# A change to a kernel

A Trainium2 kernel in raw Bass. Each change is traced through the code before it is run; then its result is given, and at the end why.

## The inputs

From the reference program:

~~~python
kernel_name = 'mk_recurrent_d1_jaxref_r8_84aeb4'
_drawn_inputs = setup_inputs
def setup_inputs(seed: int=0):
    np.random.seed(seed)
    _w = jnp.asarray
    def _L0_attn_setup():
        import jax, jax.numpy as jnp
        import numpy as np
        H = 512
        D = 1024
        N = 16
        K = 4
        R = 32
        BATCH = 1
        L = 256
        EPS = 1e-06
        def _rmsnorm(x, w):
            return x * jax.lax.rsqrt(jnp.mean(x * x, axis=-1, keepdims=True) + EPS) * w
        key = jax.random.key(seed)
        ks = jax.random.split(key, 10)
        s = 0.02
        return {'hidden_states': jax.random.normal(ks[0], (BATCH, L, H), jnp.float32), 'W_in': jax.random.normal(ks[1], (2 * D, H), jnp.float32) * s, 'conv_w': jax.random.normal(ks[2], (D, K), jnp.float32) * s, 'conv_b': jax.random.normal(ks[3], (D,), jnp.float32) * s, 'Wx': jax.random.normal(ks[4], (R + 2 * N, D), jnp.float32) * s, 'dt_ln_w': jnp.ones((R,), jnp.float32), 'b_ln_w': jnp.ones((N,), jnp.float32), 'c_ln_w': jnp.ones((N,), jnp.float32), 'Wdt': jax.random.normal(ks[5], (D, R), jnp.float32) * s, 'dt_bias': jax.random.normal(ks[6], (D,), jnp.float32) * s, 'A': -jnp.exp(jax.random.normal(ks[7], (D, N), jnp.float32) * 0.5), 'D_param': jnp.ones((D,), jnp.float32), 'W_out': jax.random.normal(ks[8], (H, D), jnp.float32) * s}
    _L0_attn_in = _L0_attn_setup()
    def _L0_ffn_setup():
        import jax, jax.numpy as jnp
        import numpy as np
        HIDDEN = 512
        INTER = 1376
        key = jax.random.key(seed)
        k0, k1, k2, k3 = jax.random.split(key, 4)
        scale_h = 1.0 / np.sqrt(HIDDEN)
        scale_i = 1.0 / np.sqrt(INTER)
        return {'x': jax.random.normal(k0, (4, 32, HIDDEN), dtype=jnp.float32), 'w_gate': jax.random.normal(k1, (INTER, HIDDEN), dtype=jnp.float32) * scale_h, 'w_up': jax.random.normal(k2, (INTER, HIDDEN), dtype=jnp.float32) * scale_h, 'w_down': jax.random.normal(k3, (HIDDEN, INTER), dtype=jnp.float32) * scale_i}
    _L0_ffn_in = _L0_ffn_setup()
    _d = {'L0_attn_hidden_states': _L0_attn_in['hidden_states'], 'L0_attn_W_in': _L0_attn_in['W_in'], 'L0_attn_conv_w': _L0_attn_in['conv_w'], 'L0_attn_conv_b': _L0_attn_in['conv_b'], 'L0_attn_Wx': _L0_attn_in['Wx'], 'L0_attn_dt_ln_w': _L0_attn_in['dt_ln_w'], 'L0_attn_b_ln_w': _L0_attn_in['b_ln_w'], 'L0_attn_c_ln_w': _L0_attn_in['c_ln_w'], 'L0_attn_Wdt': _L0_attn_in['Wdt'], 'L0_attn_dt_bias': _L0_attn_in['dt_bias'], 'L0_attn_A': _L0_attn_in['A'], 'L0_attn_D_param': _L0_attn_in['D_param'], 'L0_attn_W_out': _L0_attn_in['W_out'], 'L0_ffn_w_gate': _L0_ffn_in['w_gate'], 'L0_ffn_w_up': _L0_ffn_in['w_up'], 'L0_ffn_w_down': _L0_ffn_in['w_down']}
    _x0 = _d['L0_attn_hidden_states']
    _d['L0_attn_hidden_states'] = jax.random.normal(jax.random.fold_in(jax.random.key(seed), 1), (4, 512, 512), dtype=_x0.dtype)
    del _x0
    return _d
def setup_inputs(seed=0):
    import zlib
    import numpy as np
    out = dict(_drawn_inputs(seed))
    spreads = {'L0_attn_dt_ln_w': (1.0, 0.2),
     'L0_attn_b_ln_w': (1.0, 0.2),
     'L0_attn_c_ln_w': (1.0, 0.2),
     'L0_attn_D_param': (1.0, 0.2)}
    factors = {}
    for name, (base, spread) in spreads.items():
        noise = np.random.default_rng([zlib.crc32(name.encode()), seed]).standard_normal(out[name].shape)
        drawn = base * np.exp(spread * noise) if base else spread * noise
        out[name] = jnp.asarray(drawn.astype(out[name].dtype))
    for name, factor in factors.items():
        out[name] = (out[name] * factor).astype(out[name].dtype)
    return out
~~~

## The kernel

This version passes the check below. Parts that the changes do not touch are left out, as marked.

~~~python
import numpy as np
import concourse.bass as bass
from concourse import mybir
from concourse.alu_op_type import AluOpType as ALU
from contextlib import ExitStack
NB, T, H, D, N, R, KC, I = 4, 512, 512, 1024, 16, 32, 4, 1376
P = 128
KH, KD, KI, TC = H // P, D // P, -(-I // P), T // P
HF = 2
JH = KD // HF
JQ = 2
QH = JH // JQ
UNITS = N * HF
F = R + 2 * N
LN_EPS, RMS_EPS = 1e-5, 1e-6
W_RING, HI_RING, B_RING, S_RING, LOG_RING = 2, 2, 2, 3, 6
G = R + 1
FN = F + 1
E_OUT, E_GATE, E_FFN, E_U, E_DOWN = 0, KD // 2, KD, KD + KI, KD + KI + KD // 2
N_OUT, N_DOWN = KD // 2, -(-KI // 2)
ENTRIES = E_DOWN + N_DOWN
SPLITS = E_DOWN - E_GATE
AT_OUT, AT_GATE, AT_FFN = 0, KD // 2, KD
AT_XT = AT_FFN + KI
AT_U = AT_XT + 1
AT_DOWN = AT_U + KD // 2
AT_SSM, AT_DTT = AT_DOWN + 3, UNITS - 1
AT_LN = AT_FFN + 2
ENTRY_AT = ([(AT_OUT + e, E_OUT + e) for e in range(KD // 2)] + [(AT_GATE + e, E_GATE + e) for e in range(KD // 2)]
            + [(AT_FFN + e, E_FFN + e) for e in range(KI)] + [(AT_U + e, E_U + e) for e in range(KD // 2)]
            + [(AT_DOWN + e, E_DOWN + e) for e in range(ENTRIES - E_DOWN)])
SPLIT_AT = {**{AT_GATE + e: E_GATE + e for e in range(KD // 2 + KI)}, **{AT_U + e - (e < HI_RING): E_U + e for e in range(KD // 2)}}
def build(nc, x, w_ring, w_x, w_dt, conv_w, conv_b, a_par, d_par, ln_w, ident_d, out):
    fp32 = mybir.dt.float32
    fp32r = mybir.dt.float32r
    ACT = mybir.ActivationFunctionType
    AX = mybir.AxisListType
    ctx = ExitStack()
    with ctx:
        def sb(name, shape, dtype=fp32):
            return ctx.enter_context(nc.sbuf_tensor("sb_" + name, shape, dtype))
        def ps(name):
            return ctx.enter_context(nc.psum_tensor(name, [P, T], fp32))
        def sem(name):
            return ctx.enter_context(nc.semaphore(name))
        wx = sb("wx", [P, KD, F])
# ... lines 47 to 59 left out
        un = sb("un", [P, KD, T])
        u = sb("u", [P, KD, T])
        delta = sb("delta", [P, KD, T])
        v = sb("v", [P, KD, T])
        sgate = sb("sgate", [P, KD, T])
        ssm = sb("ssm", [P, TC, F])
        nrm = sb("nrm", [P, TC, FN])
# ... lines 67 to 73 left out
        gffn = sb("gffn", [P, TC, H])
        S = sb("S", [P, KI, T])
# ... lines 76 to 80 left out
        xres = S[:, 0:TC, :]
        o = S[:, TC:2 * TC, :]
        log_r = [S[:, TC + r, :] for r in range(LOG_RING)]
        pj = [ps(f"pj{i}") for i in range(4)]
        aux = [ps(f"aux{i}") for i in range(2)]
        hT = [ps(f"hT{i}") for i in range(2)]
        xT_bank = [aux[0], aux[1], pj[2], pj[3]]
        yb_bank = [hT[0], hT[1], aux[0], aux[1]]
        u_bank = [pj[j % 4] for j in range(6)] + aux
        gate_bank = aux + pj + aux
        b_dram = nc.dram_tensor("b_rows", [N, T], fp32, kind="Internal").ap()
        const_in = sem("const_in")
        init_done = sem("init_done")
        half_done = sem("half_done")
# ... lines 95 to 106 left out
        u_ps = sem("u_ps")
        tap0_done = sem("tap0_done")
        tap_done = sem("tap_done")
        th_done = sem("th_done")
        th1_done = sem("th1_done")
        u_done = sem("u_done")
        ssm_ps = sem("ssm_ps")
        sq_done = sem("sq_done")
# ... lines 115 to 125 left out
        sp_done = sem("sp_done")
        del_done = sem("del_done")
# ... lines 128 to 136 left out
        sg_done = sem("sg_done")
# ... lines 138 to 149 left out
        og_done = sem("og_done")
        o_done = sem("o_done")
# ... lines 152 to 154 left out
        N_CONST = 16 * (len(consts) + 1)
        SU = UNITS * QH
        def loaded(b, k, no_u=False):
            a_seq = len(range(k % W_RING, ENTRIES, W_RING))
            u_seq = len([e for e in range(E_U, E_DOWN) if e % W_RING == k % W_RING])
            return 16 * (b * a_seq + k // W_RING + 1 - (u_seq if no_u else 0))
        def split(b, k):
            return KD // 2 + b * SPLITS + k - E_GATE + 1
        def wait_used(eng, b, k, first):
            if k < E_GATE and first or E_GATE <= k < E_DOWN:
                eng.wait_ge(lo_done, split(b, k) if k >= E_GATE else k + 1)
            elif k < E_GATE:
                eng.wait_ge(out_used, (b - 1) * N_OUT + k + 1)
            else:
                eng.wait_ge(dn_used, b * N_DOWN + k - E_DOWN + 1)
        def sequences(eng, body):
            body(0, True, False)
            with eng.Fori(1, NB - 1) as b:
                body(b, False, False)
            body(NB - 1, False, True)
        def rows(dram, b):
            return dram[bass.ds(b, 1), :, :].rearrange("o (c p) h -> p (o c) h", p=P)
        block = ctx.enter_context(nc.Block())
        @block.sync
        def _(sp):
            def load(k, source):
                sp.dma_start(ring[:, k % W_RING], w_ring[source]).then_inc(w_in[k % W_RING], 16)
            def b_rows(c):
                sp.wait_ge(dtT_done, c + 1)
                sp.dma_start(b_dram, dtB[G:G + N, :]).then_inc(b_out, 16)
                sp.wait_ge(b_out, (c + 1) * 16)
                for n in range(B_RING):
                    sp.dma_start(bb[:, n, :], b_dram[n, :].partition_broadcast(P)).then_inc(b_in[n], 16)
            sp.dma_start(xt, rows(x, 0)).then_inc(x_in, 16)
            for dst, src in consts:
                sp.dma_start(dst[:], src).then_inc(const_in, 16)
            sp.dma_start(lnw[:, :], ln_w.partition_broadcast(P)).then_inc(const_in, 16)
            for e in range(KD // 2):
                if e >= W_RING:
                    sp.wait_ge(lo_done, e - W_RING + 1)
                load(e, E_U + e)
            b_rows(0)
            def sequence(b, first, last):
                entry_at = dict(ENTRY_AT)
                for i in range(UNITS):
                    k = entry_at.get(i)
                    if k is not None and not (last and E_U <= k < E_DOWN) and not (first and k + W_RING < E_GATE):
                        nxt = k + W_RING
                        while last and E_U <= nxt < E_DOWN:
                            nxt += W_RING
                        if nxt < ENTRIES:
                            wait_used(sp, b, k, first)
                            load(nxt, nxt)
                    if i % HF == HF - 1 and i // HF + B_RING < N:
                        m = i // HF + B_RING
                        sp.wait_ge(dBu_done, b * SU + (i + 1) * QH)
                        sp.dma_start(bb[:, m % B_RING, :], b_dram[m, :].partition_broadcast(P)).then_inc(b_in[m % B_RING], 16)
                for k in range(ENTRIES - W_RING, ENTRIES):
                    wait_used(sp, b, k, first)
                    load(k % W_RING, E_OUT + k % W_RING)
                sp.dma_start(xres, rows(x, b)).then_inc(xr_in, 16)
                if not last:
                    b_rows(b + 1)
            sequences(sp, sequence)
            for k in range(W_RING, N_OUT):
                wait_used(sp, NB, k - W_RING, False)
                load(k, E_OUT + k)
            sp.wait_ge(o_done, NB * TC)
            sp.dma_start(rows(out, NB - 1), o).then_inc(out_dma, 16)
            sp.wait_ge(out_dma, NB * 16)
        @block.scalar
        def _(act):
# ... lines 227 to 229 left out
            def round_x(c):
                for k in range(KH):
                    act.wait_ge(xT_ps, c * KH + k + 1)
                    nc.scalar.copy(x_hi[:, k, :], xT_bank[k][:, :]).then_inc(xh_done, 1)
            def round_w(slot, k):
                nc.scalar.copy(w_hi[:, (k - E_GATE) % HI_RING], ring[:, slot]).then_inc(hi_done, 1)
# ... lines 236 to 247 left out
            def round_first(e):
                act.wait_ge(w_in[e % W_RING], 16 * (e // W_RING + 1))
                if e >= HI_RING:
                    act.wait_ge(u_ps, 2 * (e - HI_RING + 1))
                round_w(e % W_RING, E_U + e)
            def first_tap(c, j):
                act.wait_ge(u_ps, c * KD + j + 1)
                nc.scalar.activation(un[:, j, :], u_bank[j][:, :], ACT.Identity, bias=cb[:, j:j + 1],
                                     scale=cw[:, j, KC - 1:KC]).then_inc(tap0_done, 1)
            def conv_tanh(c, j):
                act.wait_ge(tap_done, (c * KD + j + 1) * (KC - 1))
                if j >= TC:
                    act.wait_ge(u_done, c * KD + j - TC + 1)
                nc.scalar.activation(gffn[:, j % TC, :], un[:, j, :], ACT.Tanh).then_inc(th_done, 1)
            def conv_plus1(c, j):
                act.wait_ge(th_done, c * KD + j + 1)
                nc.scalar.activation(gffn[:, j % TC, :], gffn[:, j % TC, :], ACT.Copy, bias=1.0).then_inc(th1_done, 1)
            def squares(c):
                act.wait_ge(ssm_ps, c + 1)
                p_ssm = aux[0][:, 0:TC * F].rearrange("p (c f) -> p c f", f=F)
                nc.scalar.copy(ssm[:, :, :], p_ssm).then_inc(sq_done, 1)
                nc.scalar.activation(nrm[:, :, 0:R], p_ssm[:, :, 0:R], ACT.Square).then_inc(sq_done, 1)
                nc.scalar.activation(nrm[:, :, G:FN], p_ssm[:, :, R:F], ACT.Square).then_inc(sq_done, 1)
            def hand_dt(c):
                act.wait_ge(dtT_ps, c + 1)
                if not (isinstance(c, int) and c == 0):
                    act.wait_ge(dBu_done, c * SU)
                nc.scalar.copy(dtB[:, :], aux[1][0:G + N, :]).then_inc(dtT_done, 1)
                nc.scalar.preload_act_table_set("natural_log_exp_and_others")
            def softplus(c, p):
                pair = (2 * p, 2 * p + 1)
                k = c * 3 * KD + 6 * p
                for j in pair:
                    act.wait_ge(z_ps, c * KD + j + 1)
                    if j >= LOG_RING:
                        act.wait_ge(del_done, c * KD + j - LOG_RING + 1)
                    nc.scalar.activation(log_r[j % LOG_RING], pj[j % 4][:, :], ACT.Abs).then_inc(sp_done, 1)
                for j in pair:
                    act.wait_ge(sp_done, k + j % 2 + 1)
                    nc.scalar.activation(log_r[j % LOG_RING], log_r[j % LOG_RING], ACT.Exp, scale=-1.0).then_inc(sp_done, 1)
                for j in pair:
                    act.wait_ge(sp_done, k + j % 2 + 3)
                    nc.scalar.activation(log_r[j % LOG_RING], log_r[j % LOG_RING], ACT.Ln, bias=1.0).then_inc(sp_done, 1)
            for e in range(HI_RING):
                round_first(e)
# ... lines 293 to 297 left out
                        round_first(j // 2 + HI_RING)
                if j > 0:
                    conv_tanh(0, j - 1)
            squares(0)
            hand_dt(0)
            def sequence(b, first, last):
                def decay(i, q):
                    n, hf, s = i // HF, i % HF, i * QH + q
                    if n == 0:
                        act.wait_ge(del_done, b * KD + hf * JH + (q + 1) * JQ)
                    if s >= S_RING:
                        act.wait_ge(scan_done, b * SU + s - S_RING + 1)
                    for e in range(JQ):
                        j = hf * JH + q * JQ + e
                        done = nc.scalar.activation(dA[:, s % S_RING, e, 1:T], delta[:, j, 1:T], ACT.Exp,
                                                    scale=apar[:, j, n:n + 1])
                    done.then_inc(dA_done, 1)
                def side(i):
                    if i in (AT_GATE + 1, AT_GATE + 2):
                        if i == AT_GATE + 1 and not first:
                            act.wait_ge(out_used, b * N_OUT)
                        for j in range(*((0, JH) if i == AT_GATE + 1 else (JH, KD))):
                            nc.scalar.activation(u[:, j, :], un[:, j, :], ACT.Copy,
                                                 scale=dpar[:, j:j + 1]).then_inc(ud_done, 1)
                    if i == AT_GATE + 3 and not last:
                        act.wait_ge(ud_done, (b + 1) * KD)
                        act.wait_ge(v_done, (b + 1) * (KD // JQ))
                        act.dma_start(xt, rows(x, b + 1)).then_inc(x_in, 16)
                    if i == AT_FFN + 1 and not first:
                        act.wait_ge(o_done, b * TC)
                        act.dma_start(rows(out, b - 1), o).then_inc(out_dma, 16)
                    e = i - AT_GATE - 2
                    if 0 <= e < KD // 2:
                        for j in (2 * e, 2 * e + 1):
                            act.wait_ge(gt_ps, b * KD + j + 1)
                            nc.scalar.activation(sgate[:, j, :], gate_bank[j][:, :], ACT.Tanh, scale=0.5).then_inc(gtt_done, 1)
                    t = i - AT_FFN - 2
                    if 0 <= t < KI:
                        act.wait_ge(fg_ps, b * KI + t + 1)
                        if t >= TC:
                            act.wait_ge(fs_done, b * KI + t - TC + 1)
                        nc.scalar.activation(gffn[:, t % TC, :], pj[2 * t % 4][:, :], ACT.Tanh, scale=0.5).then_inc(fth_done, 1)
                    e = i - AT_U - 4
                    if 0 <= e < KD // 2 and not last:
                        if e == 0:
                            act.wait_ge(fs_done, (b + 1) * KI)
                        for j in (2 * e, 2 * e + 1):
                            conv_tanh(b + 1, j)
                        for j in (2 * e, 2 * e + 1):
                            conv_plus1(b + 1, j)
                    e = i - AT_U - 2
                    if 0 <= e < KD // 2 and not last:
                        for j in (2 * e, 2 * e + 1):
                            first_tap(b + 1, j)
                    if i == AT_SSM + 3 and not last:
                        squares(b + 1)
                    if i == UNITS - 1:
                        act.wait_ge(fs_done, (b + 1) * KI)
                        if not last:
                            act.wait_ge(u_done, (b + 2) * KD)
                        act.wait_ge(dn_used, (b + 1) * N_DOWN)
                        for c in range(TC):
                            nc.scalar.activation(gffn[:, c, :], pj[c][:, :], ACT.Tanh, scale=0.5).then_inc(gth_done, 1)
# ... lines 361 to 377 left out
        def _(pool):
            pool.wait_ge(init_done, 4)
            def power_ln(c):
                pool.wait_ge(ln_var, c + 1)
                nc.gpsimd.tensor_tensor(rstd[:, 1, :], rstd[:, 0, :], half[:, 0:TC], ALU.pow).then_inc(ln_rstd, 1)
            def power_rms(c):
                pool.wait_ge(mse_done, (c + 1) * 2)
                nc.gpsimd.tensor_tensor(ms[:, 2].rearrange("p c g -> p (c g)"), ms[:, 1].rearrange("p c g -> p (c g)"),
                                        half[:, :], ALU.pow).then_inc(rms_done, 1)
            def rest_w(slot, k, count):
                pool.wait_ge(hi_done, count)
                nc.gpsimd.tensor_tensor(w_lo[:, (k - E_GATE) % HI_RING], ring[:, slot], w_hi[:, (k - E_GATE) % HI_RING].bitcast(fp32),
                                        ALU.subtract).then_inc(lo_done, 1)
            def times_gate(b, first_j, end_j):
                for j in range(first_j, end_j):
                    pool.wait_ge(yu_done, b * KD + j + 1)
                    nc.gpsimd.tensor_tensor(u[:, j, :], u[:, j, :], sgate[:, j, :], ALU.mult).then_inc(yg_done, 1)
            for e in range(HI_RING):
                rest_w(e % W_RING, E_U + e, e + 1)
            power_ln(0)
            for e in range(HI_RING, KD // 2):
                rest_w(e % W_RING, E_U + e, e + 1)
            power_rms(0)
            def sequence(b, first, last):
                for i in range(UNITS):
                    n, hf = i // HF, i % HF
                    if i == AT_LN + TC + 2 and not last:
                        power_ln(b + 1)
                    if hf == 0:
                        pool.wait_ge(b_in[n % B_RING], b * 16 * (N // B_RING) + 16 * (n // B_RING + 1))
                    for q in range(QH):
                        s = i * QH + q
                        j = hf * JH + q * JQ
                        if n == 0:
                            pool.wait_ge(v_done, b * (KD // JQ) + j // JQ + 1)
                        if s >= S_RING:
                            pool.wait_ge(scan_done, b * SU + s - S_RING + 1)
                        nc.gpsimd.tensor_tensor(dBu[:, s % S_RING, :, :], v[:, j:j + JQ, :],
                                                bb[:, n % B_RING, :].unsqueeze(1).to_broadcast([P, JQ, T]),
                                                ALU.mult).then_inc(dBu_done, 1)
                    if i in SPLIT_AT and not (last and SPLIT_AT[i] >= E_U):
                        k = SPLIT_AT[i]
                        rest_w(k % W_RING, k, split(b, k))
                    e = i - AT_U - 4
                    if 0 <= e < KD // 2 and not last:
                        for j in (2 * e, 2 * e + 1):
                            pool.wait_ge(th1_done, b * KD + j + 1)
                            nc.gpsimd.tensor_tensor(un[:, j, :], gffn[:, j % TC, :], un[:, j, :], ALU.mult).then_inc(u_done, 1)
                    if i < HF and not first:
                        times_gate(b - 1, *((2, JH) if i == 0 else (JH, KD)))
                if not last:
                    power_rms(b + 1)
                times_gate(b, 0, 2)
            sequences(pool, sequence)
            times_gate(NB - 1, 2, KD)
        @block.vector
        def _(dve):
# ... lines 435 to 438 left out
            def ln_stats(c, t):
                if t == 0:
                    dve.wait_ge(x_in, (c + 1) * 16)
                nc.vector.bn_stats(stats[:, t, :], xt[:, t, :]).then_inc(ln_stat, 1)
            def ln_variance(c):
                dve.wait_ge(ln_stat, (c + 1) * TC)
                nc.vector.tensor_tensor(mv[:, 0, :], stats[:, :, 1], stats[:, :, 4], ALU.add).then_inc(ln_aggr, 1)
                nc.vector.tensor_tensor(mv[:, 1, :], stats[:, :, 1], stats[:, :, 4], ALU.subtract).then_inc(ln_aggr, 1)
                nc.vector.tensor_tensor(mv[:, 2, :], stats[:, :, 2], stats[:, :, 5], ALU.add).then_inc(ln_aggr, 1)
                dve.wait_ge(ln_aggr, c * 6 + 3)
                nc.vector.tensor_scalar(mv[:, 0, :], mv[:, 0, :], 0.5, None, ALU.mult).then_inc(ln_aggr, 1)
                nc.vector.tensor_tensor(mv[:, 1, :], mv[:, 1, :], mv[:, 1, :], ALU.mult).then_inc(ln_aggr, 1)
                nc.vector.tensor_scalar(mv[:, 2, :], mv[:, 2, :], 1.0 / H, LN_EPS, ALU.mult, ALU.add).then_inc(ln_aggr, 1)
                dve.wait_ge(ln_aggr, c * 6 + 6)
                nc.vector.scalar_tensor_tensor(out=rstd[:, 0, :], in0=mv[:, 1, :], scalar=0.25, in1=mv[:, 2, :],
                                               op0=ALU.mult, op1=ALU.add).then_inc(ln_var, 1)
            def ln_apply(c, t):
                if t == 0:
                    dve.wait_ge(ln_rstd, c + 1)
                nc.vector.tensor_scalar(xt[:, t, :], xt[:, t, :], mv[:, 0, t:t + 1], rstd[:, 1, t:t + 1],
                                        ALU.subtract, ALU.mult).then_inc(xn_done, 1)
            def rest_x(c):
                for k in range(KH):
                    dve.wait_ge(xh_done, c * KH + k + 1)
                    nc.vector.tensor_tensor(x_lo[:, k, :], xT_bank[k][:, :], x_hi[:, k, :].bitcast(fp32),
                                            ALU.subtract).then_inc(xT_done, 1)
            def taps(c, j):
                acc = un[:, j, :]
                for k in range(1, KC):
                    if k == 1:
                        dve.wait_ge(tap0_done, c * KD + j + 1)
                    else:
                        dve.wait_ge(tap_done, (c * KD + j) * (KC - 1) + k - 1)
                    nc.vector.scalar_tensor_tensor(
                        out=acc[:, k:T], in0=u_bank[j][:, 0:T - k], scalar=cw[:, j, KC - 1 - k:KC - k],
                        in1=acc[:, k:T], op0=ALU.mult, op1=ALU.add).then_inc(tap_done, 1)
            def conv_silu(c, j):
                dve.wait_ge(th_done, c * KD + j + 1)
                nc.vector.scalar_tensor_tensor(out=un[:, j, :], in0=gffn[:, j % TC, :], scalar=1.0, in1=un[:, j, :],
                                               op0=ALU.add, op1=ALU.mult).then_inc(u_done, 1)
            def rms_squares(c):
                dve.wait_ge(sq_done, (c + 1) * 3)
                nc.vector.tensor_reduce(ms[:, 0, :, 0:1], nrm[:, :, 0:R], AX.X, ALU.add).then_inc(ms_done, 1)
                nc.vector.tensor_reduce(ms[:, 0, :, 1:3], nrm[:, :, G:FN].rearrange("p c (g n) -> p c g n", n=N),
                                        AX.X, ALU.add).then_inc(ms_done, 1)
                dve.wait_ge(ms_done, (c + 1) * 2)
                nc.vector.tensor_scalar(ms[:, 1, :, 0:1], ms[:, 0, :, 0:1], 1.0 / R, RMS_EPS, ALU.mult, ALU.add).then_inc(mse_done, 1)
                nc.vector.tensor_scalar(ms[:, 1, :, 1:3], ms[:, 0, :, 1:3], 1.0 / N, RMS_EPS, ALU.mult, ALU.add).then_inc(mse_done, 1)
            def rms_apply(c):
                dve.wait_ge(rms_done, c + 1)
                nc.vector.tensor_tensor(ssm[:, :, 0:R], ssm[:, :, 0:R], ms[:, 2, :, 0:1].to_broadcast([P, TC, R]),
                                        ALU.mult).then_inc(nm_done, 1)
                bc = ssm[:, :, R:F].rearrange("p c (g n) -> p c g n", n=N)
                nc.vector.tensor_tensor(bc, bc, ms[:, 2, :, 1:3].unsqueeze(3).to_broadcast([P, TC, 2, N]),
                                        ALU.mult).then_inc(nm_done, 1)
                dve.wait_ge(nm_done, (c + 1) * 2)
                w = lnw[:, :].unsqueeze(1)
                nc.vector.tensor_tensor(nrm[:, :, 0:R], ssm[:, :, 0:R], w[:, :, 0:R].to_broadcast([P, TC, R]),
                                        ALU.mult).then_inc(nrm_done, 1)
                nc.vector.tensor_tensor(nrm[:, :, G:FN], ssm[:, :, R:F], w[:, :, R:F].to_broadcast([P, TC, 2 * N]),
                                        ALU.mult).then_inc(nrm_done, 1)
            def hand_c(c):
                dve.wait_ge(nrm_done, (c + 1) * 2)
                nc.vector.tensor_copy(cs[:, :, :], nrm[:, :, G + N:FN]).then_inc(cs_done, 1)
            def step_size(c, j):
                dve.wait_ge(sp_done, c * 3 * KD + 6 * (j // 2) + 5 + j % 2)
                nc.vector.scalar_tensor_tensor(out=delta[:, j, :], in0=pj[j % 4][:, :], scalar=0.0, in1=log_r[j % LOG_RING],
                                               op0=ALU.max, op1=ALU.add).then_inc(del_done, 1)
            def inputs(c, p):
                j = p * JQ
                dve.wait_ge(del_done, c * KD + j + JQ)
                nc.vector.tensor_tensor(v[:, j:j + JQ, :], delta[:, j:j + JQ, :], un[:, j:j + JQ, :],
                                        ALU.mult).then_inc(v_done, 1)
            def times_g(b, part):
                if part == 0:
                    dve.wait_ge(out_used, (b + 1) * N_OUT)
                for c in range(part * TC // 2, (part + 1) * TC // 2):
                    nc.vector.scalar_tensor_tensor(out=o[:, c, :], in0=pj[c][:, :], scalar=0.25, in1=gffn[:, c, :],
                                                   op0=ALU.mult, op1=ALU.mult).then_inc(og_done, 1)
            def residual(b, part):
                if part == 0:
                    dve.wait_ge(xr_in, (b + 1) * 16)
                for c in range(part * TC // 2, (part + 1) * TC // 2):
                    dve.wait_ge(og_done, b * TC + c + 1)
                    nc.vector.tensor_tensor(o[:, c, :], o[:, c, :], xres[:, c, :], ALU.add).then_inc(o_done, 1)
            for t in range(TC):
                ln_stats(0, t)
            ln_variance(0)
            dve.wait_ge(const_in, N_CONST)
            nc.vector.tensor_scalar(cw[:, :, :], cw[:, :, :], 0.5, None, ALU.mult).then_inc(half_done, 1)
            nc.vector.tensor_scalar(cb[:, :], cb[:, :], 0.5, None, ALU.mult).then_inc(half_done, 1)
            for t in range(TC):
                ln_apply(0, t)
            rest_x(0)
            dve.wait_ge(half_done, 2)
            for j in range(KD + 1):
                if j < KD:
                    taps(0, j)
                if j > 0:
                    conv_silu(0, j - 1)
            rms_squares(0)
            rms_apply(0)
            hand_c(0)
# ... lines 542 to 545 left out
            def sequence(b, first, last):
# ... lines 547 to 558 left out
                def ffn_tile(t, part):
# ... lines 560 to 567 left out
                    else:
                        dve.wait_ge(fu_ps, b * KI + t + 1)
                        dve.wait_ge(fs_done, b * KI + t + 1)
                        nc.vector.scalar_tensor_tensor(out=S[:, t, :], in0=S[:, t, :], scalar=0.5, in1=pj[(2 * t + 1) % 4][:, :],
                                                       op0=ALU.mult, op1=ALU.mult).then_inc(f_done, 1)
                def side(i, part):
                    if i == AT_GATE + 1 and not first:
                        times_g(b - 1, part)
                    if i == AT_GATE + 3 and not first:
                        residual(b - 1, part)
                    e = i - AT_GATE - 2
                    if 0 <= e < KD // 2:
                        j = 2 * e + part
                        dve.wait_ge(gtt_done, b * KD + j + 1)
                        nc.vector.scalar_tensor_tensor(out=sgate[:, j, :], in0=sgate[:, j, :], scalar=1.0,
                                                       in1=gate_bank[j][:, :], op0=ALU.add, op1=ALU.mult).then_inc(sg_done, 1)
                    t = i - AT_FFN - 2
                    if 0 <= t < KI:
                        ffn_tile(t, part)
                    if not last:
                        if 0 <= i - AT_LN < TC and part == 1:
                            ln_stats(b + 1, i - AT_LN)
                        if i == AT_LN + TC and part == 1:
                            ln_variance(b + 1)
                        if 0 <= i - AT_LN - TC - 2 < 2:
                            ln_apply(b + 1, 2 * (i - AT_LN - TC - 2) + part)
                        if i == AT_XT + 1 and part == 1:
                            rest_x(b + 1)
                        e = i - AT_U - 2
                        if 0 <= e < KD // 2:
                            taps(b + 1, 2 * e + part)
                        if i == AT_SSM + 3 and part == 0:
                            rms_squares(b + 1)
                        if i == AT_SSM + 4 and part == 0:
                            rms_apply(b + 1)
                    if i == UNITS - 1:
                        for c in range(part * TC // 2, (part + 1) * TC // 2):
                            dve.wait_ge(gth_done, b * TC + c + 1)
                            nc.vector.scalar_tensor_tensor(out=gffn[:, c, :], in0=gffn[:, c, :], scalar=1.0, in1=pj[c][:, :],
                                                           op0=ALU.add, op1=ALU.mult).then_inc(g_done, 1)
# ... lines 608 to 641 left out
            sequences(dve, sequence)
            for part in range(2):
                times_g(NB - 1, part)
                residual(NB - 1, part)
        @block.tensor
        def _(pe):
            pe.wait_ge(const_in, N_CONST)
            def transpose_x(c, k):
                if k == 0:
                    pe.wait_ge(xn_done, (c + 1) * TC)
                for t in range(TC):
                    done = nc.tensor.transpose(xT_bank[k][:, t * P:(t + 1) * P], xt[:, t, k * P:(k + 1) * P], ident[:, :])
                done.then_inc(xT_ps, 1)
            def from_x(bank, k, part, ready):
                hi, lo = w_hi[:, (k - E_GATE) % HI_RING, part], w_lo[:, (k - E_GATE) % HI_RING, part]
                products = [(w, xs, kk) for w, xs in ((lo, x_hi), (hi, x_lo), (hi, x_hi)) for kk in range(KH)]
                for p, (w, xs, kk) in enumerate(products):
                    done = nc.tensor.matmul(bank[:, :], w[:, kk * P:(kk + 1) * P], xs[:, kk, :],
                                            start=(p == 0), stop=(p == len(products) - 1))
                done.then_inc(ready, 1)
            def to_ssm(c, t):
                if t == 0:
                    pe.wait_ge(u_done, (c + 1) * KD)
                for j in range(KD):
                    done = nc.tensor.matmul(aux[0][:, t * F:(t + 1) * F], un[:, j, t * P:(t + 1) * P], wx[:, j, :],
                                            start=(j == 0), stop=(j == KD - 1))
                if t == TC - 1:
                    done.then_inc(ssm_ps, 1)
            def transpose_dt(c):
                pe.wait_ge(nrm_done, (c + 1) * 2)
                for t in range(TC):
                    done = nc.tensor.matmul(aux[1][0:G + N, t * P:(t + 1) * P], nrm[:, t, 0:G + N], ident[:, :],
                                            start=True, stop=True)
                done.then_inc(dtT_ps, 1)
            def to_delta(c, j):
                if j == 0:
                    pe.wait_ge(dtT_done, c + 1)
                if j >= 4:
                    pe.wait_ge(del_done, c * KD + j - 3)
                nc.tensor.matmul(pj[j % 4][:, :], wdt[:, j * P:(j + 1) * P], dtB[0:G, :],
                                 start=True, stop=True).then_inc(z_ps, 1)
            for k in range(KH):
                transpose_x(0, k)
            pe.wait_ge(xT_done, KH)
            for j in range(KD):
                if j % 2 == 0:
                    pe.wait_ge(lo_done, j // 2 + 1)
                if 4 <= j < 6:
                    pe.wait_ge(tap_done, (j - 3) * (KC - 1))
                from_x(u_bank[j], E_U + j // 2, j % 2, u_ps)
            for t in range(TC):
                to_ssm(0, t)
            transpose_dt(0)
            pe.wait_ge(tap_done, KD * (KC - 1))
            for j in range(KD):
                to_delta(0, j)
            def out_part(b, e, part, end=False):
                j = 2 * e + part
                if part == 0:
                    pe.wait_ge(w_in[e % W_RING], loaded(b, E_OUT + e, end))
                pe.wait_ge(yg_done, (b - 1) * KD + j + 1)
                for c in range(TC):
                    done = nc.tensor.matmul(pj[c][:, :], u[:, j, c * P:(c + 1) * P], ring[:, e % W_RING, part, :],
                                            start=(j == 0), stop=(j == KD - 1))
                if part == 1:
                    done.then_inc(out_used, 1)
            def sequence(b, first, last):
                def weights(k):
                    if k < E_DOWN:
                        pe.wait_ge(lo_done, split(b, k))
                    else:
                        pe.wait_ge(w_in[k % W_RING], loaded(b, k, last))
                def job(i, part):
# ... lines 715 to 732 left out
                    if 0 <= t < KI:
                        if part == 0:
                            weights(E_FFN + t)
                        if t < 2:
                            pe.wait_ge(sg_done, b * KD + 3 + 2 * t + part)
                        else:
                            pe.wait_ge(f_done if part else fs_done, b * KI + t - 1)
                        from_x(pj[(2 * t + part) % 4], E_FFN + t, part, fu_ps if part else fg_ps)
                    if i == AT_XT and part == 0 and not last:
                        pe.wait_ge(f_done, (b + 1) * KI - 1)
                        pe.wait_ge(sg_done, (b + 1) * KD)
                        for k in range(KH):
                            transpose_x(b + 1, k)
                    e = i - AT_U
                    if 0 <= e < KD // 2 and not last:
# ... lines 748 to 758 left out
                    if 0 <= e and t < KI:
# ... lines 760 to 769 left out
                        if part == 1 or t == KI - 1:
                            done.then_inc(dn_used, 1)
                    t = 2 * (i - AT_SSM) + part
                    if 0 <= t < TC and not last:
                        to_ssm(b + 1, t)
                    if i == AT_DTT and part == 0 and not last:
                        transpose_dt(b + 1)
                if not first:
# ... lines 778 to 789 left out
                def y_back(j):
                    if j >= 4:
                        pe.wait_ge(yu_done, b * KD + j - 3)
                    for c in range(TC):
                        done = nc.tensor.transpose(yb_bank[j % 4][:, c * P:(c + 1) * P], yT[:, c, j * P:(j + 1) * P],
                                                   ident[:, :])
                    done.then_inc(yb_ps, 1)
# ... lines 797 to 812 left out
def kernel(**inputs):
    import concourse.bacc as bacc
    from concourse.bass_utils import run_bass_kernel_spmd
    def get(name):
        return np.asarray(inputs[name])
    def tiles(w):
        return np.ascontiguousarray(w.reshape(-1, P, w.shape[1]).transpose(1, 0, 2))
    def pad(w):
        return np.concatenate([w, np.zeros((KI * P - I, w.shape[1]), w.dtype)])
    def pad(w, rows):
        return np.concatenate([w, np.zeros((rows - w.shape[0], w.shape[1]), w.dtype)])
    def columns(w):
        return w.reshape(KH, P, -1, P).transpose(2, 1, 0, 3).reshape(-1, P, KH * P)
    def entry(w):
        return w.reshape(-1, 2, P, H).transpose(0, 2, 1, 3)
# ... lines 828 to 850 left out
    for name in arrays:
        arrays[name] = np.ascontiguousarray(arrays[name])
        args.append(nc.dram_tensor(name, arrays[name].shape, mybir.dt.float32, kind="ExternalInput").ap())
    out = nc.dram_tensor("out", (NB, T, H), mybir.dt.float32, kind="ExternalOutput").ap()
# ... lines 855 to 858 left out
~~~

## The check

Each version is built for the chip and then run in the instruction-level simulator with its race detector on. The run must end, and the outputs must be finite and agree with the reference within bounds. A version can fail by a data race, a semaphore race, a deadlock, NaN or inf, wrong values, a read of memory that it has not written, or a refusal by the build. The simulator fills memory that was never written with NaN and refuses most reads of bytes that still belong to an earlier tile.

## Change 1, to the kernel above

~~~diff
--- before.py
+++ after.py
@@ -16,6 +16,7 @@
 W_RING, HI_RING, B_RING, S_RING, LOG_RING = 2, 2, 2, 3, 6
 G = R + 1
 FN = F + 1
+Z_MAX = 88.0
 E_OUT, E_GATE, E_FFN, E_U, E_DOWN = 0, KD // 2, KD, KD + KI, KD + KI + KD // 2
 N_OUT, N_DOWN = KD // 2, -(-KI // 2)
 ENTRIES = E_DOWN + N_DOWN
@@ -276,17 +277,13 @@
                 nc.scalar.preload_act_table_set("natural_log_exp_and_others")
             def softplus(c, p):
                 pair = (2 * p, 2 * p + 1)
-                k = c * 3 * KD + 6 * p
                 for j in pair:
                     act.wait_ge(z_ps, c * KD + j + 1)
                     if j >= LOG_RING:
                         act.wait_ge(del_done, c * KD + j - LOG_RING + 1)
-                    nc.scalar.activation(log_r[j % LOG_RING], pj[j % 4][:, :], ACT.Abs).then_inc(sp_done, 1)
+                    nc.scalar.activation(log_r[j % LOG_RING], pj[j % 4][:, :], ACT.Exp).then_inc(sp_done, 1)
                 for j in pair:
-                    act.wait_ge(sp_done, k + j % 2 + 1)
-                    nc.scalar.activation(log_r[j % LOG_RING], log_r[j % LOG_RING], ACT.Exp, scale=-1.0).then_inc(sp_done, 1)
-                for j in pair:
-                    act.wait_ge(sp_done, k + j % 2 + 3)
+                    act.wait_ge(sp_done, c * 2 * KD + 4 * p + j % 2 + 1)
                     nc.scalar.activation(log_r[j % LOG_RING], log_r[j % LOG_RING], ACT.Ln, bias=1.0).then_inc(sp_done, 1)
             for e in range(HI_RING):
                 round_first(e)
@@ -298,6 +295,7 @@
                         round_first(j // 2 + HI_RING)
                 if j > 0:
                     conv_tanh(0, j - 1)
+                    conv_plus1(0, j - 1)
             squares(0)
             hand_dt(0)
             def sequence(b, first, last):
@@ -313,17 +311,18 @@
                                                     scale=apar[:, j, n:n + 1])
                     done.then_inc(dA_done, 1)
                 def side(i):
-                    if i in (AT_GATE + 1, AT_GATE + 2):
-                        if i == AT_GATE + 1 and not first:
+                    e = i - AT_GATE - 1
+                    if 0 <= e < KD // 2:
+                        if e == 0 and not first:
                             act.wait_ge(out_used, b * N_OUT)
-                        for j in range(*((0, JH) if i == AT_GATE + 1 else (JH, KD))):
+                        for j in (2 * e, 2 * e + 1):
                             nc.scalar.activation(u[:, j, :], un[:, j, :], ACT.Copy,
                                                  scale=dpar[:, j:j + 1]).then_inc(ud_done, 1)
-                    if i == AT_GATE + 3 and not last:
+                    if i == AT_GATE + 5 and not last:
                         act.wait_ge(ud_done, (b + 1) * KD)
                         act.wait_ge(v_done, (b + 1) * (KD // JQ))
                         act.dma_start(xt, rows(x, b + 1)).then_inc(x_in, 16)
-                    if i == AT_FFN + 1 and not first:
+                    if i == AT_FFN + 3 and not first:
                         act.wait_ge(o_done, b * TC)
                         act.dma_start(rows(out, b - 1), o).then_inc(out_dma, 16)
                     e = i - AT_GATE - 2
@@ -392,11 +391,17 @@
                 for j in range(first_j, end_j):
                     pool.wait_ge(yu_done, b * KD + j + 1)
                     nc.gpsimd.tensor_tensor(u[:, j, :], u[:, j, :], sgate[:, j, :], ALU.mult).then_inc(yg_done, 1)
+            def conv_silu(c, j):
+                pool.wait_ge(th1_done, c * KD + j + 1)
+                nc.gpsimd.tensor_tensor(un[:, j, :], gffn[:, j % TC, :], un[:, j, :], ALU.mult).then_inc(u_done, 1)
+            power_ln(0)
             for e in range(HI_RING):
                 rest_w(e % W_RING, E_U + e, e + 1)
-            power_ln(0)
-            for e in range(HI_RING, KD // 2):
-                rest_w(e % W_RING, E_U + e, e + 1)
+            for j in range(KD):
+                e = j // 2 + HI_RING
+                if j % 2 == 0 and e < KD // 2:
+                    rest_w(e % W_RING, E_U + e, e + 1)
+                conv_silu(0, j)
             power_rms(0)
             def sequence(b, first, last):
                 for i in range(UNITS):
@@ -421,8 +426,7 @@
                     e = i - AT_U - 4
                     if 0 <= e < KD // 2 and not last:
                         for j in (2 * e, 2 * e + 1):
-                            pool.wait_ge(th1_done, b * KD + j + 1)
-                            nc.gpsimd.tensor_tensor(un[:, j, :], gffn[:, j % TC, :], un[:, j, :], ALU.mult).then_inc(u_done, 1)
+                            conv_silu(b + 1, j)
                     if i < HF and not first:
                         times_gate(b - 1, *((2, JH) if i == 0 else (JH, KD)))
                 if not last:
@@ -457,8 +461,8 @@
                     dve.wait_ge(ln_rstd, c + 1)
                 nc.vector.tensor_scalar(xt[:, t, :], xt[:, t, :], mv[:, 0, t:t + 1], rstd[:, 1, t:t + 1],
                                         ALU.subtract, ALU.mult).then_inc(xn_done, 1)
-            def rest_x(c):
-                for k in range(KH):
+            def rest_x(c, first_k, end_k):
+                for k in range(first_k, end_k):
                     dve.wait_ge(xh_done, c * KH + k + 1)
                     nc.vector.tensor_tensor(x_lo[:, k, :], xT_bank[k][:, :], x_hi[:, k, :].bitcast(fp32),
                                             ALU.subtract).then_inc(xT_done, 1)
@@ -472,10 +476,6 @@
                     nc.vector.scalar_tensor_tensor(
                         out=acc[:, k:T], in0=u_bank[j][:, 0:T - k], scalar=cw[:, j, KC - 1 - k:KC - k],
                         in1=acc[:, k:T], op0=ALU.mult, op1=ALU.add).then_inc(tap_done, 1)
-            def conv_silu(c, j):
-                dve.wait_ge(th_done, c * KD + j + 1)
-                nc.vector.scalar_tensor_tensor(out=un[:, j, :], in0=gffn[:, j % TC, :], scalar=1.0, in1=un[:, j, :],
-                                               op0=ALU.add, op1=ALU.mult).then_inc(u_done, 1)
             def rms_squares(c):
                 dve.wait_ge(sq_done, (c + 1) * 3)
                 nc.vector.tensor_reduce(ms[:, 0, :, 0:1], nrm[:, :, 0:R], AX.X, ALU.add).then_inc(ms_done, 1)
@@ -501,9 +501,9 @@
                 dve.wait_ge(nrm_done, (c + 1) * 2)
                 nc.vector.tensor_copy(cs[:, :, :], nrm[:, :, G + N:FN]).then_inc(cs_done, 1)
             def step_size(c, j):
-                dve.wait_ge(sp_done, c * 3 * KD + 6 * (j // 2) + 5 + j % 2)
-                nc.vector.scalar_tensor_tensor(out=delta[:, j, :], in0=pj[j % 4][:, :], scalar=0.0, in1=log_r[j % LOG_RING],
-                                               op0=ALU.max, op1=ALU.add).then_inc(del_done, 1)
+                dve.wait_ge(sp_done, c * 2 * KD + 4 * (j // 2) + 3 + j % 2)
+                nc.vector.scalar_tensor_tensor(out=delta[:, j, :], in0=log_r[j % LOG_RING], scalar=Z_MAX, in1=pj[j % 4][:, :],
+                                               op0=ALU.min, op1=ALU.max).then_inc(del_done, 1)
             def inputs(c, p):
                 j = p * JQ
                 dve.wait_ge(del_done, c * KD + j + JQ)
@@ -515,12 +515,11 @@
                 for c in range(part * TC // 2, (part + 1) * TC // 2):
                     nc.vector.scalar_tensor_tensor(out=o[:, c, :], in0=pj[c][:, :], scalar=0.25, in1=gffn[:, c, :],
                                                    op0=ALU.mult, op1=ALU.mult).then_inc(og_done, 1)
-            def residual(b, part):
-                if part == 0:
+            def residual(b, c):
+                if c == 0:
                     dve.wait_ge(xr_in, (b + 1) * 16)
-                for c in range(part * TC // 2, (part + 1) * TC // 2):
-                    dve.wait_ge(og_done, b * TC + c + 1)
-                    nc.vector.tensor_tensor(o[:, c, :], o[:, c, :], xres[:, c, :], ALU.add).then_inc(o_done, 1)
+                dve.wait_ge(og_done, b * TC + c + 1)
+                nc.vector.tensor_tensor(o[:, c, :], o[:, c, :], xres[:, c, :], ALU.add).then_inc(o_done, 1)
             for t in range(TC):
                 ln_stats(0, t)
             ln_variance(0)
@@ -529,13 +528,10 @@
             nc.vector.tensor_scalar(cb[:, :], cb[:, :], 0.5, None, ALU.mult).then_inc(half_done, 1)
             for t in range(TC):
                 ln_apply(0, t)
-            rest_x(0)
+            rest_x(0, 0, KH)
             dve.wait_ge(half_done, 2)
-            for j in range(KD + 1):
-                if j < KD:
-                    taps(0, j)
-                if j > 0:
-                    conv_silu(0, j - 1)
+            for j in range(KD):
+                taps(0, j)
             rms_squares(0)
             rms_apply(0)
             hand_c(0)
@@ -573,8 +569,8 @@
                 def side(i, part):
                     if i == AT_GATE + 1 and not first:
                         times_g(b - 1, part)
-                    if i == AT_GATE + 3 and not first:
-                        residual(b - 1, part)
+                    if 0 <= i - AT_GATE - 2 < TC and part == 1 and not first:
+                        residual(b - 1, i - AT_GATE - 2)
                     e = i - AT_GATE - 2
                     if 0 <= e < KD // 2:
                         j = 2 * e + part
@@ -591,8 +587,8 @@
                             ln_variance(b + 1)
                         if 0 <= i - AT_LN - TC - 2 < 2:
                             ln_apply(b + 1, 2 * (i - AT_LN - TC - 2) + part)
-                        if i == AT_XT + 1 and part == 1:
-                            rest_x(b + 1)
+                        if i == AT_XT + 1:
+                            rest_x(b + 1, 2 * part, 2 * part + 2)
                         e = i - AT_U - 2
                         if 0 <= e < KD // 2:
                             taps(b + 1, 2 * e + part)
@@ -642,7 +638,8 @@
             sequences(dve, sequence)
             for part in range(2):
                 times_g(NB - 1, part)
-                residual(NB - 1, part)
+                for c in range(part * TC // 2, (part + 1) * TC // 2):
+                    residual(NB - 1, c)
         @block.tensor
         def _(pe):
             pe.wait_ge(const_in, N_CONST)
@@ -659,14 +656,9 @@
                     done = nc.tensor.matmul(bank[:, :], w[:, kk * P:(kk + 1) * P], xs[:, kk, :],
                                             start=(p == 0), stop=(p == len(products) - 1))
                 done.then_inc(ready, 1)
-            def to_ssm(c, t):
-                if t == 0:
-                    pe.wait_ge(u_done, (c + 1) * KD)
-                for j in range(KD):
-                    done = nc.tensor.matmul(aux[0][:, t * F:(t + 1) * F], un[:, j, t * P:(t + 1) * P], wx[:, j, :],
-                                            start=(j == 0), stop=(j == KD - 1))
-                if t == TC - 1:
-                    done.then_inc(ssm_ps, 1)
+            def to_ssm(t, j):
+                return nc.tensor.matmul(aux[0][:, t * F:(t + 1) * F], un[:, j, t * P:(t + 1) * P], wx[:, j, :],
+                                        start=(j == 0), stop=(j == KD - 1))
             def transpose_dt(c):
                 pe.wait_ge(nrm_done, (c + 1) * 2)
                 for t in range(TC):
@@ -689,8 +681,11 @@
                 if 4 <= j < 6:
                     pe.wait_ge(tap_done, (j - 3) * (KC - 1))
                 from_x(u_bank[j], E_U + j // 2, j % 2, u_ps)
-            for t in range(TC):
-                to_ssm(0, t)
+            for j in range(KD):
+                pe.wait_ge(u_done, j + 1)
+                for t in range(TC):
+                    done = to_ssm(t, j)
+            done.then_inc(ssm_ps, 1)
             transpose_dt(0)
             pe.wait_ge(tap_done, KD * (KC - 1))
             for j in range(KD):
@@ -738,10 +733,13 @@
                         else:
                             pe.wait_ge(f_done if part else fs_done, b * KI + t - 1)
                         from_x(pj[(2 * t + part) % 4], E_FFN + t, part, fu_ps if part else fg_ps)
+                    if i == AT_XT - 1 and part == 1 and not last:
+                        pe.wait_ge(sg_done, (b + 1) * KD)
+                        for k in range(2):
+                            transpose_x(b + 1, k)
                     if i == AT_XT and part == 0 and not last:
                         pe.wait_ge(f_done, (b + 1) * KI - 1)
-                        pe.wait_ge(sg_done, (b + 1) * KD)
-                        for k in range(KH):
+                        for k in range(2, KH):
                             transpose_x(b + 1, k)
                     e = i - AT_U
                     if 0 <= e < KD // 2 and not last:
@@ -771,7 +769,12 @@
                             done.then_inc(dn_used, 1)
                     t = 2 * (i - AT_SSM) + part
                     if 0 <= t < TC and not last:
-                        to_ssm(b + 1, t)
+                        if t == 0:
+                            pe.wait_ge(u_done, (b + 2) * KD)
+                        for j in range(KD):
+                            done = to_ssm(t, j)
+                        if t == TC - 1:
+                            done.then_inc(ssm_ps, 1)
                     if i == AT_DTT and part == 0 and not last:
                         transpose_dt(b + 1)
                 if not first:
~~~

### Trace

1. Inventory, in diff order.
 - New constant `Z_MAX`.
 - ACT `softplus`: Abs/Exp/Ln becomes Exp/Ln. It touches `log_r`, `pj` and `sp_done` (16 per sequence instead of 24).
 - ACT prologue adds `conv_plus1(0, j - 1)` (`gffn`, `th1_done`).
 - ACT `side`: the `u = un*D` copies spread over four units. The x load moves to AT_GATE+5, the out store to AT_FFN+3.
 - Pool: `conv_silu` (`un`, `u_done`) also in the prologue, interleaved with `rest_w`. `power_ln(0)` comes first.
 - DVE: `rest_x` split, `conv_silu` removed, `step_size` uses min/max, `residual` is per chunk.
 - PE: `to_ssm` is one matmul. The prologue loops j outside and t inside, with wait `u_done >= j + 1`. Two transposes move to AT_XT-1.

2. Softplus counts. The pair p adds 4: two Exp, two Ln. Sequence c starts at 16c. For j=0, Ln waits 1 and `step_size` waits 3; for j=1, 2 and 4. For p=3, j=7, Ln waits 14 and `step_size` 16, which is the total. Next sequence: 16+1. The counts match. Value: max(min(ln(1+e^z), 88), z) is softplus for moderate z; weights scaled by 0.02 keep z small, so Exp does not overflow. DVE takes one PSUM tensor (`pj`) and one SBUF tensor, which the PSUM rule of the Trainium skill (at most one tensor input from PSUM) allows.

3. `th1_done` base. Pool now waits c*KD+j+1 with c=b+1 in the body. The prologue adds 8 increments on ACT, so `conv_silu(1, 0)` waits 9, the ninth. `conv_plus1` waits `th_done`, so `gffn` is complete before Pool multiplies. `gffn` slot reuse: `conv_tanh(0, 4)` waits u_done >= 1, from Pool's read of slot 0. The counts close.

4. Can the Pool interleave stall? Pool order: power_ln, rest_w 0, 1, rest_w 2, conv_silu 0, 1, rest_w 3, conv_silu 2..7. `rest_w(3)` comes after u_done=2. conv_silu 0 and 1 need tap_done 3 and 6, thus u_ps 1 and 2, which `rest_w(0)` supplies through lo_done. `power_ln(0)` needs `ln_var`, from x alone. PE for j=4 needs lo_done 3 and tap_done 3; for j=6 lo_done 4. No circle in the printed lines. Lines 293 to 297 of the ACT loop are left out.

5. Side moves. AT_GATE=4, AT_FFN=8, AT_LN=10. The u copies run at i=5..8; the x load at i=9 waits ud_done for all 8 before a DVE `ln_stats` at i=10. `residual` runs at i=6..9, chunk c after og_done c+1; the store at i=11 waits o_done b*4. S tile 0 is first an FFN matter at t=0, i=10, after the residual reads of `xres`. `ffn_tile` is partly left out, so its wait on `out_dma` is not judged.

6. Early transposes. AT_XT=19, so k=0,1 go at i=18, part 1, into aux[0], aux[1]. xn_done for the four chunks comes at i=16, 17. sg_done (b+1)*8 frees the gate's use of aux. Does `round_x` overwrite `x_hi` under `from_x`? In `job`, from_x t=10 is issued before the transpose at i=18, and the Trainium skill's TensorE page states that matmuls start and complete in program order, so `xT_ps` implies the FFN reads are done. Parts of `job` are left out. `rest_x` splits k 0,1 and 2,3 without changing the counts.

7. The prologue `to_ssm`, first its wait. Before: `pe.wait_ge(u_done, (c + 1) * KD)`, so all of u_done=8. Now: `pe.wait_ge(u_done, j + 1)`. The write goes to `aux[0][:, t * F:(t + 1) * F]`. Who else uses aux[0] then? `u_bank = [pj[j % 4][...] for j in range(6)] + aux`, so u_bank[6] is aux[0]. PE fills it with from_x(u_bank[6], ...). Its readers are ACT `first_tap(0, 6)`, `u_bank[j][:, :]`, and the three DVE taps, `in0=u_bank[j][:, 0:T - k]`.

8. Run by hand. KD=8. PE issues from_x for j=0..7. Its waits: lo_done up to 4, tap_done 3 at j=4 and 6 at j=5. Then u_done >= 1; step 4 gives u_done >= 2 already by lo_done 4. So trip j=0 writes aux[0] columns 0:64, 64:128, 128:192, 192:256 (F=64) right after from_x(u_bank[7]).
 The taps of j=6 are tap_done 19, 20, 21. Is there any path from tap_done=21 or tap0_done=7 to that write? u_done=1 comes from Pool `conv_silu(0, 0)`, after th1_done=1, after th_done=1, after tap_done=3. lo_done=4 is after u_done=2, so tap_done 6. Neither reaches tap 21. `pe.wait_ge(tap_done, KD * (KC - 1))` stands after `transpose_dt(0)`, too late.

9. Does a later trip close it? Trip j=6 waits u_done 7, which implies tap_done 21, but trips 0..5 have written aux[0] already. The removed full wait was what ordered it: u_done=8 followed every tap. So the PE write and the DVE and ACT reads of aux[0] are unordered, at columns 0:256, in the same bank and all quadrants. The Trainium skill's PSUM page also says a TensorE write and a VectorE read on one bank and quadrant at once raise a collision.

10. Written-bits of the same loop. Trip j=0 has `start=(j == 0)` for t=0,1,2,3 in one bank. Per that page, `first_mm` clears the bits of the whole 2 KiB bank over the written quadrants. After t=3 only columns 192:256 keep their bits. Trip j=1, t=0 lacks the flag, finds a clear bit and overwrites: the j=0 product is lost for t=0,1,2. The totals for three quarters of sequence 0 are finite and wrong. In the loop body the j loop is inner, one group at a time, so sequences 1 to 3 are not hit.

11. Weighing. Two faults stand in the prologue: an unordered overwrite of aux[0] (u_bank[6]) under the taps, and lost partial sums in interleaved groups. The overwrite is met during the run, before any output comparison, and holds on every schedule since no wait path links the two. The race detector would report it first; wrong values would follow if only values were compared.

Verdict before the run: it fails with a data race (chance of passing: 2 in 100).

### Result

The version failed with a data race.

~~~text
PsumBankConflict: PSUM bank conflict (core 0): Activation READ(aux0) and the earlier PE WRITE(aux0) both use PSUM bank 4, partitions 0-31, and nothing orders them: the earlier instruction is PE instruction #114 and engine Activation is only synchronized with PE instructions through #100.
Prior Instruction I-6164 :  PE Matmult out=[dt.float32@aux0_set+64:[[512, 128], [1, 64]]] in=[dt.float32@sb_wx_set:[[512, 128], [1, 64]], dt.float32@sb_un_set+128:[[4096, 128], [1, 128]]] start_tensor_calc=True stop_tensor_calc=False tile_size=(128, 128) tile_position=(0, 0) 
Current Instruction I-506 : ACT Activation wait:S[u_ps]>=7 out=[dt.float32@sb_un_set+3072:[[4096, 128], [1, 512]]] in=[dt.float32@aux0_set:[[512, 128], [1, 512]], dt.float32@sb_cb_set+6:[[8, 128], [1, 1]], dt.float32@sb_cw_set+27:[[32, 128], [1, 1]], 0] func=ActivationFunctionType.Identity  update:S[tap0_done]++1
~~~

## Trying a fix

Steps 8 and 9 found this: PE #114 is the prologue's `to_ssm(1, 0)` at `aux0+64`, and the Activation read with `u_ps>=7` and un offset 3072 is `first_tap(0, 6)`. Step 10's fault in the same loop also needs mending.

~~~diff
--- before.py
+++ after.py
@@ -682,7 +682,9 @@
                     pe.wait_ge(tap_done, (j - 3) * (KC - 1))
                 from_x(u_bank[j], E_U + j // 2, j % 2, u_ps)
-            for j in range(KD):
-                pe.wait_ge(u_done, j + 1)
-                for t in range(TC):
+            pe.wait_ge(tap_done, (KD - 1) * (KC - 1))
+            for t in range(TC):
+                for j in range(KD):
+                    if t == 0:
+                        pe.wait_ge(u_done, j + 1)
                     done = to_ssm(t, j)
             done.then_inc(ssm_ps, 1)
~~~

The wait for `tap_done` 21 follows all three taps of j=6, whose first waits for `tap0_done` 7, so both readers of aux[0] precede PE's write. Each column group finishes its eight products before the next start flag, and `u_done` is still awaited per j during t=0. The wait precedes nothing that the taps need, so it closes no circle. The left-out lines and the moved steps remain the main risk. Chance of passing: 86 in 100.

The patched version passed the check.

The run confirms that ordering PE's first `to_ssm` product in `aux[0]` after tap 21, with j innermost, passes the whole check; no chip run was made. It does not prove the wait or the loop order alone. The patch cures both faults. It gives up part of the early start: no product begins before `tap_done` 21, and only the t=0 products follow `u_done` tile by tile, while t=1 to 3 come after `u_done` 8. The printed lines show no other place to mend.

## Why change 1 failed

The deciding rule is that two engines' uses of one PSUM bank and quadrant need an order between them. It is the check's own, and the Trainium skill's PSUM page agrees: simultaneous use raises an error, and reads return wrong data. Before the change, `u_done` 8 gave that order for `aux[0]`. A chip is exposed too: the tap input can also be overwritten (not run).

The trace in hindsight. Steps 7 to 9 decided it and hold: they name `aux[0]` as `u_bank[6]`, the reader `first_tap(0, 6)`, and the removed full wait. Step 10's second fault follows from the PSUM page's zero region, but the first run stopped at the bank conflict and does not show it. The patched version removes it as well by putting j innermost, as the loop body of change 1 already had it. Step 4 rested partly on the left-out ACT loop, step 5 on `ffn_tile`, and step 6 on `job`, where `t` for `from_x` is not printed. The patched version leaves those parts of the change in place and passes.

To carry over. When a full wait before a matmul group is split into per-tile waits, list every earlier use of the destination PSUM bank by another engine, under the bank's other names too, and check that what the group's first matmul waits for still covers them. When the accumulation loop moves outward, check also that no start flag falls in a bank and quadrant where another group is open and still has products to add.
